# A change to a kernel

A Trainium2 kernel in raw Bass. Each change is traced through the code before it is run; then its result is given, and at the end why.

## The inputs

From the reference program:

~~~python
kernel_name = 'mk_recurrent_d1_jaxref_r8_89405d'
_drawn_inputs = setup_inputs
def setup_inputs(seed: int=0):
    np.random.seed(seed)
    _w = jnp.asarray
    def _L0_attn_setup():
        import jax, jax.numpy as jnp
        import numpy as np
        D = 128
        H = 16
        DH = D // H
        key = jax.random.key(seed)
        ks = jax.random.split(key, 7)
        s = 0.02
        return {'z': jax.random.normal(ks[0], (8, 128, D), dtype=jnp.float32), 'ln_w': jnp.ones((D,), dtype=jnp.float32), 'ln_b': jnp.zeros((D,), dtype=jnp.float32), 'W_qkv': jax.random.normal(ks[1], (D, 3 * D), dtype=jnp.float32) * s, 'b_qkv': jnp.zeros((3 * D,), dtype=jnp.float32), 'W_proj': jax.random.normal(ks[2], (D, D), dtype=jnp.float32) * s, 'b_proj': jnp.zeros((D,), dtype=jnp.float32)}
    _L0_attn_in = _L0_attn_setup()
    def _L0_ffn_setup():
        import jax, jax.numpy as jnp
        import numpy as np
        from jax import lax
        D = 128
        H = 512
        E = 8
        TOPK = 2
        key = jax.random.key(seed)
        ks = jax.random.split(key, 7)
        s = 0.02
        return {'x': jax.random.normal(ks[0], (2, 256, D), dtype=jnp.float32), 'W1': jax.random.normal(ks[1], (E, D, H), dtype=jnp.float32) * s, 'b1': jnp.zeros((E, H), dtype=jnp.float32), 'W2': jax.random.normal(ks[2], (E, H, D), dtype=jnp.float32) * s, 'b2': jnp.zeros((E, D), dtype=jnp.float32), 'Wr': jax.random.normal(ks[3], (D, E), dtype=jnp.float32) * s, 'br': jnp.zeros((E,), dtype=jnp.float32)}
    _L0_ffn_in = _L0_ffn_setup()
    _d = {'L0_attn_z': _L0_attn_in['z'], 'L0_attn_ln_w': _L0_attn_in['ln_w'], 'L0_attn_ln_b': _L0_attn_in['ln_b'], 'L0_attn_W_qkv': _L0_attn_in['W_qkv'], 'L0_attn_b_qkv': _L0_attn_in['b_qkv'], 'L0_attn_W_proj': _L0_attn_in['W_proj'], 'L0_attn_b_proj': _L0_attn_in['b_proj'], 'L0_ffn_W1': _L0_ffn_in['W1'], 'L0_ffn_b1': _L0_ffn_in['b1'], 'L0_ffn_W2': _L0_ffn_in['W2'], 'L0_ffn_b2': _L0_ffn_in['b2'], 'L0_ffn_Wr': _L0_ffn_in['Wr'], 'L0_ffn_br': _L0_ffn_in['br']}
    _x0 = _d['L0_attn_z']
    _d['L0_attn_z'] = jax.random.normal(jax.random.fold_in(jax.random.key(seed), 1), (4, 1024, 128), dtype=_x0.dtype)
    del _x0
    return _d
def setup_inputs(seed=0):
    import zlib
    import numpy as np
    out = dict(_drawn_inputs(seed))
    spreads = {'L0_attn_ln_w': (1.0, 0.6),
     'L0_attn_ln_b': (0.0, 0.8),
     'L0_attn_b_qkv': (0.0, 0.8),
     'L0_attn_b_proj': (0.0, 0.8),
     'L0_ffn_b1': (0.0, 0.8),
     'L0_ffn_b2': (0.0, 0.1),
     'L0_ffn_br': (0.0, 0.1)}
    factors = {'L0_attn_W_qkv': 8.0, 'L0_attn_W_proj': 8.0, 'L0_ffn_W1': 2.961, 'L0_ffn_W2': 2.671}
    for name, (base, spread) in spreads.items():
        noise = np.random.default_rng([zlib.crc32(name.encode()), seed]).standard_normal(out[name].shape)
        drawn = base * np.exp(spread * noise) if base else spread * noise
        out[name] = jnp.asarray(drawn.astype(out[name].dtype))
    for name, factor in factors.items():
        out[name] = (out[name] * factor).astype(out[name].dtype)
    return out
~~~

## The kernel

This version passes the check below. Parts that the changes do not touch are left out, as marked.

~~~python
from contextlib import ExitStack
import concourse.bass as bass
from concourse import mybir
ALU = mybir.AluOpType
ACT = mybir.ActivationFunctionType
AX = mybir.AxisListType
F32 = mybir.dt.float32
F32R = mybir.dt.float32r
BF16 = mybir.dt.bfloat16
I32 = mybir.dt.int32
P = 128
TG = 512
TT = TG // P
PARTS = 3
QROWS = 96
SROWS = QROWS + PARTS
VC = 32
# ... lines 18 to 32 left out
def run_slots(slots, *plans):
    for s in slots:
        for plan, shift in plans:
            for step in plan.get(s + shift, []):
                step()
def attention_and_experts(nc, x, ln_w, ln_b, w_qkv, b_qkv, w_proj, b_proj, w1, b1, w2, b2, w_r, b_r, out):
    B, N, D = x.shape
    E, _, HID = w1.shape
    H = 16
    DH = D // H
    SCALE = float(DH) ** -0.5
    NG = B * N // TG
    HC = HID // P
    HT = E * HC
    KT = N // P
    NT = N // P
    NHEAD = B * H
    HB = 4
    RAW = 8
    NIT = NHEAD // HB
    LAG = 6
    assert D == P and N % TG == 0 and N // TG == 2 and HID % P == 0
    x_g = x.rearrange("b (g t p) d -> (b g) p t d", p=P, t=TT)
    out_g = out.rearrange("b (g t p) d -> (b g) p t d", p=P, t=TT)
    q_dram = nc.dram_tensor("q_parts_dram", (B, D, PARTS, N), BF16, kind="Internal").ap()
    k_dram = nc.dram_tensor("k_parts_dram", (PARTS, B, D, PARTS, N), BF16, kind="Internal").ap()
    w_dram = nc.dram_tensor("expert_w_dram", (NG, TT, E, P), F32, kind="Internal").ap()
    m_dram = nc.dram_tensor("neg_max_dram", (HB, PARTS * NT, P), BF16, kind="Internal").ap()
    q_rows = q_dram.rearrange("b r i t -> (b r i) t")
    k_rows = k_dram.rearrange("j b r i t -> j (b r i) t")
    with ExitStack() as ctx:
# ... lines 64 to 67 left out
        xh = sb("xn_t_hi", [P, NG, TG], F32R)
        xl = sb("xn_t_lo", [P, NG, TG], F32R)
        ffn = sb("ffn_t", [P, NG, TG])
        v_sb = sb("v_sb", [P, B * KT, D])
        q_st = sb("q_stack", [P, HB, N], BF16)
        k_st = sb("k_stack", [P, HB, N], BF16)
        ident = sb("ident", [P, P])
        ident_b = sb("ident_b", [P, P], BF16)
        cols = sb("cols", [P, 64])
        zero8 = sb("zero8", [P, NT])
        mx = sb("neg_max", [P, HB, NT])
        nm = sb("neg_max_rest", [P, HB, NT])
        nmp = sb("neg_max_parts", [P, HB, PARTS, NT], BF16)
# ... lines 81 to 86 left out
        wbc = fs("expert_w_bc", [P, E, TG])
        hh = fs("h_hi", [P, 4, TG], F32R)
        hl = fs("h_lo", [P, 4, TG], F32R)
        h32 = fs("h_full", [P, 2, TG])
        prod = fs("prod", [P, 2, TG])
        acc = fs("acc", [P, TG])
        xz = fs("xz", [P, TT, D])
        xnT = fs("xn_t", [P, TG])
        znT = fs("zn_t", [P, TG])
        qkf = fs("qk_full", [P, 2, TG])
        qkp = fs("qk_parts", [P, 2, PARTS, TG], BF16)
# ... lines 98 to 103 left out
        nwt = fs("newton", [P, 4, TT])
        guess = fs("guess", [P, TT], I32)
        lg = fs("logits", [P, TT, E])
        top = fs("top8", [P, TT, 8])
        rt = fs("router", [P, 6, TT, E])
        rs = fs("router_sum", [P, 2, TT])
        wT = fs("w_t", [TT * E, P])
        rows = acc[0:48, 0:P]
        nmT = wT[0:PARTS * NT, :].bitcast(BF16).rearrange("k (s p) -> k s p", s=2)
# ... lines 113 to 116 left out
        p_sb = ats("p_ring", [P, 4, N])
        v_st = ats("v_stack", [P, HB, KT, VC])
        wp_sb = ats("wp_sb", [P, D])
        o_sb = ats("o_sb", [P, 2, TG])
        o9 = ats("o_sum", [P, 2, NT, DH + 1])
        rden = ats("rden", [P, 2, NT])
        msa = ats("msa", [P, B * NT, D])
        msaT = ats("msa_t", [P, 2, TG])
        y1 = ats("y1", [P, 2, TG])
        y2 = ats("y2", [P, 2, TG])
        x_out = ats("x_out", [P, 2, TT, D])
        att_ctx.close()
        psum = ctx.enter_context(nc.psum_tensor("psum", [P, 8 * TG], F32))
# ... lines 130 to 136 stand in the diff
        def col(i):
            return cols[:, i:i + 1]
        s = {}
        def S(name):
            if name not in s:
# ... lines 142 to 148 stand in the diff
            S(name)
        s_wbc = [sem(f"s_wbc{e}") for e in range(E)]
        def wait(eng, name, it, per, k):
            if isinstance(it, int):
                if it * per + k > 0:
                    eng.wait_ge(S(name), it * per + k)
            else:
                eng.wait_ge(S(name), it * per + k)
# ... lines 157 to 162 left out
        def G(t, g):
            return t[:, g, :] if isinstance(g, int) else t[:, bass.ds(g, 1), :].rearrange("p a t -> p (a t)")
        block = ctx.enter_context(nc.Block())
        def expert_phase(eng, experts, pre, first=None, extra=None):
            full = range(HT)
            def body(g, carry=True):
                plans = [(pre(g + 1), 0), (experts(g), 0)]
                if isinstance(g, int) and g == 0:
                    plans.insert(0, (first or {}, 0))
                if carry:
                    plans.insert(0, (experts(g - 1), HT))
                run_slots(full, *plans)
            body(0, carry=False)
            with eng.Fori(1, NG - 1) as g:
                body(g)
            last = NG - 1
            run_slots(full, (experts(last - 1), HT), (extra or {}, 0), (experts(last), 0))
            run_slots(range(LAG), (extra or {}, HT), (experts(last), HT))
        QP_ST = 6 * 16
# ... lines 182 to 191 left out
        def sp_load_x(sp, g):
            def step():
                wait(sp, "t2", g, 1, 0)
                src = x_g[g] if isinstance(g, int) else x_g[bass.ds(g, 1)].rearrange("a p t d -> (a p) t d")
                sp.dma_start(xz[:, :, :], src).then_inc(S("x"), 16)
            return step
        def sp_pre(sp, g):
            b, half = (g // 2, g % 2)
            def store_w():
                wait(sp, "wT", g, 1, 1)
                dst = w_dram[g] if isinstance(g, int) else w_dram[bass.ds(g, 1)].rearrange("a t e p -> (a t) e p")
                sp.dma_start(dst.rearrange("t e p -> (t e) p"), wT[:, :]).then_inc(S("w_st"), 16)
            def cut(t, bb):
                return t[bb] if isinstance(bb, int) else t[bass.ds(bb, 1)].rearrange("a r i t -> (a r) i t")
            def store_q():
                wait(sp, "qp", g, 2, 1)
                sp.dma_start(cut(q_dram, b)[:, :, tok(half)], qkp[:, 0, :, :]).then_inc(S("qp_st"), 16)
            def store_k():
                wait(sp, "qp", g, 2, 2)
                for j in range(PARTS):
                    dst = cut(k_dram[j], b)[:, :, tok(half)]
                    sp.dma_start(dst[:, 0:PARTS - j, :], qkp[:, 1, j:PARTS, :]).then_inc(S("qp_st"), 16)
                    if j:
                        sp.dma_start(dst[:, PARTS - j:PARTS, :], qkp[:, 1, 0:j, :]).then_inc(S("qp_st"), 16)
            def tok(hf):
                return slice(hf * TG, (hf + 1) * TG) if isinstance(hf, int) else bass.ds(hf * TG, TG)
            return [store_w], [store_q, store_k]
        def sp_wbc(sp, g, e):
            def step():
                if e == 0:
                    wait(sp, "w_st", g, 16, 16)
                wait(sp, "stt", g, E, e + 1 - E)
                src = w_dram[g, :, e, :] if isinstance(g, int) else \
                    w_dram[bass.ds(g, 1), :, e, :].rearrange("a t p -> (a t) p")
                sp.dma_start(wbc[:, e, :].rearrange("p (t c) -> p t c", t=TT), src.partition_broadcast(P))\
                    .then_inc(s_wbc[e], 16)
            return step
        def sp_stage(sp, n, u):
            r0 = n * (DH * PARTS)
            def rows_of(t):
                return t[r0:r0 + DH * PARTS, :] if isinstance(n, int) else t[bass.ds(r0, DH * PARTS), :]
            for j in range(PARTS):
                lo = j * DH * PARTS
                sp.dma_start(q_st[lo:lo + DH * PARTS, u, :], rows_of(q_rows)).then_inc(S(f"st{u}"), 16)
                sp.dma_start(k_st[lo:lo + DH * PARTS, u, :], rows_of(k_rows[j])).then_inc(S(f"st{u}"), 16)
        def sp_att(sp, it, last):
            for u in range(HB):
                m = u + 1
                if not (last and m >= HB):
                    slot, mit = m % HB, it + m // HB
                    wait(sp, "mTc", mit, HB, slot + 1)
                    sp.dma_start(m_dram[slot], nmT[:, slot % 2, :]).then_inc(S("m_st"), 16)
                    wait(sp, "m_st", mit, HB * 16, (slot + 1) * 16)
                    sp.dma_start(q_st[QROWS:SROWS, slot, :],
                                 m_dram[slot].rearrange("(i t) c -> i (t c)", i=PARTS)).then_inc(S(f"m_ld{slot}"), 16)
                if not last:
                    wait(sp, "S", it, HB * 2 * KT, (u + 1) * 2 * KT)
                    sp_stage(sp, (it + 1) * HB + u, u)
        @block.sync
        def _(sp):
            sp_load_x(sp, 0)()
            for r0, r1, src in ((0, HT, b1.rearrange("e (c p) -> (e c) p", p=P)), (HT, HT + E, b2),
# ... lines 254 to 257 left out
                sp.dma_start(rows[r0:r1, :], src).then_inc(S("rows"), 16)
# ... lines 259 to 277 left out
            def body(g):
# ... lines 279 to 282 left out
                if not (isinstance(g, int) and g == NG - 1):
# ... lines 284 to 286 left out
            with sp.Fori(1, NG - 1) as g:
                body(g)
            sp.wait_ge(S("zeros"), 4)
            sp.wait_ge(S("qp_st"), (NG - 1) * QP_ST)
            for u in range(HB):
                sp_stage(sp, u, u)
            body(NG - 1)
            sp.wait_ge(S("qp_st"), NG * QP_ST)
            sp.wait_ge(S("mTc"), 1)
            sp.dma_start(m_dram[0], nmT[:, 0, :]).then_inc(S("m_st"), 16)
            sp.wait_ge(S("m_st"), 16)
            sp.dma_start(q_st[QROWS:SROWS, 0, :], m_dram[0].rearrange("(i t) c -> i (t c)", i=PARTS))\
                .then_inc(S("m_ld0"), 16)
            sp.wait_ge(S("m2"), NG * HT)
            sp.dma_start(wp_sb[:, :], w_proj).then_inc(S("wp"), 16)
            sp_att(sp, 0, False)
            with sp.Fori(1, NIT - 1) as it:
                sp_att(sp, it, False)
            sp_att(sp, NIT - 1, True)
            for g in range(NG):
# ... lines 307 to 312 left out
            for g in (NG - 2, NG - 1):
                wait(sp, "ty", 0, 0, g + 1)
                sp.dma_start(out_g[g], x_out[:, g % 2, :, :]).then_inc(S(f"out{g % 2}"), 16)
            for k in (0, 1):
                sp.wait_ge(S(f"out{k}"), 16 * (NG // 2))
            sp.wait_ge(S("qp_st"), NG * QP_ST)
            sp.wait_ge(S("w_st"), NG * 16)
            sp.wait_ge(S("m_st"), NHEAD * 16)
        @block.gpsimd
        def _(pool):
            for n, t in enumerate((ident, ident_b)):
                pool.memset(t[:, :], 0.0).then_inc(S("pool"), 1)
                pool.wait_ge(S("pool"), n + 1)
                pool.affine_select(out=t[:, :], in_=t[:, :], compare_op=ALU.not_equal, fill=1.0, base=0,
                                   pattern=[[-1, P]], channel_multiplier=1).then_inc(S("ident"), 1)
            ch = Chain(pool, S("apool"))
# ... lines 329 to 335 stand in the diff
                def third(w):
                    def step():
                        wait(pool, "p1", g, 2, w + 1)
# ... lines 339 to 345 stand in the diff
                a, r = mx[:, u, :], nm[:, u, :]
                p = [nmp[:, u, i, :] for i in range(PARTS)]
                ch.mark(pool.tensor_tensor(p[0], a, zero8[:, :], ALU.add))
                ch.sync()
                ch.mark(pool.tensor_tensor(r, a, p[0], ALU.subtract))
# ... lines 351 to 354 left out
            def newton(g, k):
                def step():
                    y, hv, a = (nwt[:, i, :] for i in (1, 2, 3))
                    wait(pool, "guess", g, 2, k)
                    for n in range(NEWTON):
                        ch.mark(pool.tensor_tensor(a, y, y, ALU.mult))
                        ch.sync()
                        ch.mark(pool.tensor_tensor(a, a, hv, ALU.mult))
                        ch.sync()
                        ch.mark(pool.tensor_scalar(a, a, 1.5, None, ALU.add))
                        if n < NEWTON - 1:
                            ch.sync()
                            ch.mark(pool.tensor_tensor(y, y, a, ALU.mult))
                            ch.sync()
                    ch.end()
                    pool.tensor_tensor(y, y, a, ALU.mult).then_inc(S("nwt"), 1)
                return step
            def experts(g):
                def add(e):
                    def step():
                        wait(pool, "stt", g, E, e + 1)
                        if e > 1:
                            wait(pool, "acc", g, E - 1, e - 1)
                        pool.tensor_tensor(acc[:, :], acc[:, :], prod[:, e % 2, :], ALU.add).then_inc(S("acc"), 1)
                    return step
                return {4 * e + 7: [add(e)] for e in range(1, E - 1)}
            run_slots(range(HT), (pre(0), 0))
            expert_phase(pool, experts, pre,
                         first={n - 3: [lambda n=n: weights_lo(pool, n)] for n in range(RAW, 2 * E)},
                         extra={17: [lambda: neg_parts(0, 0)], HT + 1: [lambda: neg_parts(0, 1)]})
            pool.wait_ge(S("m2"), NG * HT)
            pool.memset(v_st[:, :, :, DH + 1:VC], 0.0).then_inc(S("vinit"), 1)
            pool.memset(v_st[:, :, :, DH:DH + 1], 1.0).then_inc(S("vinit"), 1)
            def stage_v(it, u):
                b, h = it // (H // HB), (it % (H // HB)) * HB + u
                wait(pool, "PV", it, HB * KT // 2, (u + 1 - HB) * KT // 2)
                if isinstance(b, int):
                    src = v_sb[:, b * KT:(b + 1) * KT, h * DH:(h + 1) * DH]
                else:
                    src = v_sb[:, bass.ds(b * KT, KT), bass.ds(h * DH, DH)]
                pool.tensor_copy(v_st[:, u, :, 0:DH], src).then_inc(S("vst"), 1)
            def att(it, first, last):
                for u in range(HB):
                    if not (first and u == 0):
# ... lines 399 to 402 left out
                    elif not last:
                        neg_parts(it + 1, m - HB)
            pool.wait_ge(S("vd"), NG)
            stage_v(0, 0)
            att(0, True, False)
            with pool.Fori(1, NIT - 1) as it:
                att(it, False, False)
            att(NIT - 1, False, True)
        @block.scalar
        def _(act):
            act.wait_ge(S("cols_t"), 1)
            act.activation(cols[:, 0:NROW], b7[:, 0:NROW], ACT.Copy).then_inc(S("cols"), 1)
# ... lines 415 to 419 left out
            def pre(g):
                def x_t():
                    wait(act, "t1", g, 1, 1)
                    wait(act, "xl", g, 1, 0)
                    wait(act, "lg", g, 1, 0)
                    act.activation(xnT[:, :], b5[:, :], ACT.Copy).then_inc(S("xnT"), 1)
                def z_t():
                    if isinstance(g, int) and g == 0:
                        act.wait_ge(S("cols"), 1)
                    wait(act, "t2", g, 1, 1)
                    wait(act, "v", g, 1, 0)
                    act.activation(znT[:, :], b6[:, :], ACT.Identity, scale=col(C_LNW), bias=col(C_LNB))\
                        .then_inc(S("znT"), 1)
# ... lines 433 to 441 stand in the diff
                def tanh():
                    wait(act, "dlt", g, 1, 1)
                    act.activation(rt[:, 1, :, :], rt[:, 0, :, :], ACT.Tanh, scale=0.5).then_inc(S("th"), 1)
                def w_t():
# ... lines 446 to 452 stand in the diff
                        wait(act, "h", g, HT, i + 1)
                        wait(act, "m2", g, HT, i - 3)
                        e, c = i // HC, i % HC
                        act.activation(hh[:, i % 4, :], bank[i % 2][:, :], ACT.Gelu, bias=col(C_B1 + i))\
                            .then_inc(S("hh"), 1)
                        wait(act, "hl", g, HT, i - 1)
                        act.activation(h32[:, i % 2, :], bank[i % 2][:, :], ACT.Gelu, bias=col(C_B1 + i))\
# ... lines 460 to 466 stand in the diff
            def hi(ns):
# ... lines 468 to 474 stand in the diff
                act.activation(o_sb[:, u % 2, :], b6[:, :], ACT.Copy).then_inc(S("oe"), 1)
            def att(it, first, last):
                for u in range(HB):
                    for i in range(2 * KT):
                        kt, a = i // 2, i % 2
# ... lines 480 to 486 stand in the diff
                                o_copy(it, u - 1)
                            elif not first:
                                o_copy(it - 1, HB - 1)
                        if i == 5:
                            if u + 1 < HB:
                                neg_max_t(it, u + 1)
                            elif not last:
                                neg_max_t(it + 1, 0)
            att(0, True, False)
            with act.Fori(1, NIT - 1) as it:
                att(it, False, False)
            att(NIT - 1, False, True)
            o_copy(NIT - 1, HB - 1)
            for g in range(NG):
# ... lines 501 to 504 left out
                act.activation(msaT[:, k, :], bank[k][:, :], ACT.Copy).then_inc(S("tmc"), 1)
        @block.tensor
        def _(pe):
            pe.wait_ge(S("ident"), 2)
            pe.wait_ge(S("rows"), 6 * 16)
            pe.transpose(b7[:, 0:NROW], rows[0:NROW, :], ident[0:NROW, 0:NROW]).then_inc(S("cols_t"), 1)
            pe.wait_ge(S("const"), 4 * 16)
            def pre(g):
                def t1():
                    wait(pe, "xn", g, 1, 1)
                    wait(pe, "qf", g, 1, 0)
                    for t in range(TT):
                        m = pe.transpose(b5[:, t * P:(t + 1) * P], xz[:, t, :], ident[:, :])
                    m.then_inc(S("t1"), 1)
                def t2():
                    wait(pe, "zn", g, 1, 1)
                    wait(pe, "kf", g, 1, 0)
                    for t in range(TT):
                        m = pe.transpose(b6[:, t * P:(t + 1) * P], xz[:, t, :], ident[:, :])
                    m.then_inc(S("t2"), 1)
                def logits():
                    wait(pe, "xnT", g, 1, 1)
                    if isinstance(g, int) and g == 0:
                        pe.wait_ge(S("cols"), 1)
                    wait(pe, "vd", g, 1, 0)
                    for t in range(TT):
                        m = pe.matmul(b7[:, t * E:(t + 1) * E], xnT[:, t * P:(t + 1) * P], wr_sb[:, :],
                                      start=True, stop=True)
                    m.then_inc(S("lg"), 1)
                def qk():
                    wait(pe, "znT", g, 1, 1)
                    pe.matmul(b5[:, :], wqkv_sb[:, 0:D], znT[:, :], start=True, stop=True).then_inc(S("q"), 1)
                    pe.matmul(b6[:, :], wqkv_sb[:, D:2 * D], znT[:, :], start=True, stop=True).then_inc(S("k"), 1)
                def w_t():
                    wait(pe, "w", g, 1, 1)
                    pe.transpose(b7[0:TT * E, 0:P], rt[:, 5, :, :].rearrange("p t e -> p (t e)"), ident[:, :])\
                        .then_inc(S("wt"), 1)
                def v():
                    wait(pe, "wT", g, 1, 1)
                    for t in range(TT):
# ... lines 545 to 551 stand in the diff
                        if i == 0:
                            wait(pe, "xl", g, 1, 1)
                        if isinstance(g, int) and g == 0 and i % HC == 0:
                            n = 2 * (i // HC) + 2
                            pe.wait_ge(S("w_lo_v" if n <= RAW else "w_lo_p"), n if n <= RAW else n - RAW)
                        wait(pe, "h32", g, HT, i - 1)
                        e, c = i // HC, i % HC
                        o = bank[i % 2][:, :]
                        ws = slice(c * P, (c + 1) * P)
                        pe.matmul(o, w1h[:, e, ws], G(xh, g), start=True, stop=False)
                        pe.matmul(o, w1l[:, e, ws], G(xh, g), start=False, stop=False)
                        pe.matmul(o, w1h[:, e, ws], G(xl, g), start=False, stop=True).then_inc(S("h"), 1)
                    return step
                def down(i):
                    def step():
                        e, c = i // HC, i % HC
                        if c == 0:
                            wait(pe, "stt", g, E, e - 1)
                        o = bank[2 + e % 2][:, :]
                        ws = slice(c * D, (c + 1) * D)
                        wait(pe, "hh", g, HT, i + 1)
                        pe.matmul(o, w2h[:, e, ws], hh[:, i % 4, :], start=(c == 0), stop=False)
                        pe.matmul(o, w2l[:, e, ws], hh[:, i % 4, :], start=False, stop=False)
                        wait(pe, "hl", g, HT, i + 1)
                        pe.matmul(o, w2h[:, e, ws], hl[:, i % 4, :], start=False, stop=(c == HC - 1))\
                            .then_inc(S("m2"), 1)
                    return step
                plan = {i: [up(i)] for i in range(HT)}
                for i in range(HT):
                    plan.setdefault(i + 2, []).append(down(i))
                return plan
            def max_scores(it, u, t, early=False):
                if t == 0:
                    wait(pe, f"st{u}", it, 96, 96)
                wait(pe, "R", it, HB * NT, u * NT + t - (not early))
                first = 4 if early else 2 + 2 * (t % 2)
                for c in range(2):
# ... lines 589 to 609 stand in the diff
                    wait(pe, "vst", it, HB, u + 1)
                    wait(pe, "oe", it, HB, u)
                wait(pe, "P", it, HB * 2 * KT, u * 2 * KT + 4 * m + 4)
                for g4 in range(4):
                    kt, a = 2 * m + g4 // 2, g4 % 2
                    mm = pe.matmul(b6[VC * g4:VC * (g4 + 1), :], v_st[:, u, kt, :],
# ... lines 616 to 629 stand in the diff
                    prev = (it, u - 1) if u else (it - 1, HB - 1)
                    has_prev = not (first and u == 0)
                    wait(pe, f"m_ld{u}", it, 16, 16)
                    for j in range(KT // 2):
                        def heads_max(t):
                            if u + 2 < HB:
                                max_scores(it, u + 2, t)
# ... lines 637 to 655 stand in the diff
            pe.wait_ge(S("stt"), NG * E)
            pe.wait_ge(S("h32"), NG * HT)
            pe.wait_ge(S("kf"), NG)
            pe.wait_ge(S("vd"), NG)
            pe.wait_ge(S("R"), 2 * NT)
            att(0, True, False)
            with pe.Fori(1, NIT - 1) as it:
# ... lines 663 to 669 stand in the diff
                    m = pe.transpose(bank[g % 2][:, t * P:(t + 1) * P], msa[:, g * TT + t, :], ident[:, :])
                m.then_inc(S("tm"), 1)
            def project(g):
                if g == 0:
                    pe.wait_ge(S("wp"), 16)
                wait(pe, "tmc", 0, 0, g + 1)
                wait(pe, "y", 0, 0, g - 1)
                pe.matmul(bank[2 + g % 2][:, :], wp_sb[:, :], msaT[:, g % 2, :], start=True, stop=True)\
                    .then_inc(S("tp"), 1)
            def y_turn(g):
                wait(pe, "yg", 0, 0, g + 1)
                wait(pe, "ty", 0, 0, g - 1)
                for t in range(TT):
                    m = pe.transpose(bank[4 + g % 2][:, t * P:(t + 1) * P], y2[:, g % 2, t * P:(t + 1) * P],
                                     ident[:, :])
                m.then_inc(S("tt"), 1)
            pe.wait_ge(S("msa"), NHEAD)
            for g in range(NG + 2):
                if g < NG:
                    msa_turn(g)
                if 1 <= g <= NG:
# ... lines 691 to 694 left out
        def _(dve):
            dve.memset(q_st[64:P, :, :], 0.0).then_inc(S("zeros"), 1)
            dve.memset(k_st[64:QROWS, :, :], 0.0).then_inc(S("zeros"), 1)
            dve.memset(k_st[QROWS:P, :, :], 1.0).then_inc(S("zeros"), 1)
            dve.memset(zero8[:, :], 0.0).then_inc(S("zeros"), 1)
            ch = Chain(dve, S("dve"))
            def guess_rsqrt(k):
                def step():
                    v, y, hv = (nwt[:, i, :] for i in range(3))
                    ch.mark(dve.tensor_scalar(v, mv[:, :, 1], EPS, None, ALU.add))
                    ch.sync()
                    ch.mark(dve.tensor_scalar(guess[:, :], v.bitcast(I32), 1, None, ALU.logical_shift_right))
                    ch.mark(dve.tensor_scalar(hv, v, -0.5, None, ALU.mult))
                    ch.sync()
                    dve.tensor_scalar(y.bitcast(I32), guess[:, :], -1.0, float(RSQRT_GUESS), ALU.mult, ALU.add)\
                        .then_inc(S("guess"), 1)
                return step
            def spread(t0, t1):
                def step():
                    for t in range(t0, t1):
                        i = dve.bn_stats(st1[:, t, :], xz[:, t, :])
                    ch.mark(i)
                return step
# ... lines 718 to 723 left out
            def pre(g):
# ... lines 725 to 728 left out
                def normalise(done):
                    def step():
                        wait(dve, "nwt", g, 2, 1 if done == "xn" else 2)
                        if done == "zn":
                            wait(dve, "t1", g, 1, 1)
                        for t in range(TT):
                            i = dve.tensor_scalar(xz[:, t, :], xz[:, t, :], mv[:, t, 0:1], nwt[:, 1, t:t + 1],
                                                  ALU.subtract, ALU.mult)
                        i.then_inc(S(done), 1)
                    return step
                def high_x():
                    wait(dve, "xnT", g, 1, 1)
                    dve.tensor_copy(G(xh, g), xnT[:, :]).then_inc(S("xh"), 1)
                def low_x():
                    wait(dve, "xh", g, 1, 1)
                    dve.tensor_tensor(G(xl, g), xnT[:, :], G(xh, g).bitcast(F32), ALU.subtract)\
                        .then_inc(S("xl"), 1)
                def router_top():
                    wait(dve, "lg", g, 1, 1)
                    ch.mark(dve.tensor_tensor(lg[:, :, :], b7[:, 0:TT * E].rearrange("p (t e) -> p t e", e=E),
                                              br_bc[:, :].unsqueeze(1).broadcast_to([P, TT, E]), ALU.add))
                    ch.sync()
                    for t in range(TT):
                        i = dve.max(top[:, t, :], lg[:, t, :])
                    ch.mark(i)
                    ch.sync()
                    dve.tensor_tensor(rt[:, 0, :, :], lg[:, :, :], top[:, :, 0:1].broadcast_to([P, TT, E]),
                                      ALU.subtract).then_inc(S("dlt"), 1)
                    ch.mark(dve.tensor_tensor(rt[:, 2, :, :], lg[:, :, :], top[:, :, 1:2].broadcast_to([P, TT, E]),
                                              ALU.is_ge))
                def router_weights():
                    wait(dve, "th", g, 1, 1)
# ... lines 761 to 766 left out
                def router_sum():
# ... lines 768 to 770 left out
                    ch.mark(dve.tensor_reduce(rs[:, 0, :], rt[:, 3, :, :], AX.X, ALU.add))
                    ch.sync()
                    ch.mark(dve.reciprocal(rs[:, 1, :], rs[:, 0, :]))
                def router_done():
                    ch.end()
                    wait(dve, "wt", g, 1, 0)
# ... lines 777 to 782 stand in the diff
                        dve.tensor_copy(qkp[:, w, 1, :], qkf[:, w, :]).then_inc(S("p1"), 1)
                    return step
                def values():
                    wait(dve, "v", g, 1, 1)
                    dst = v_sb[:, g * TT:(g + 1) * TT, :] if isinstance(g, int) else v_sb[:, bass.ds(g * TT, TT), :]
                    dve.tensor_tensor(dst, b7[:, :].rearrange("p (t d) -> p t d", d=D),
                                      bv_bc[:, :].unsqueeze(1).broadcast_to([P, TT, D]), ALU.add)\
                        .then_inc(S("vd"), 1)
# ... lines 791 to 798 stand in the diff
                        wait(dve, "h32", g, HT, i + 1)
                        wait(dve, "m2", g, HT, i - 3)
                        dve.tensor_tensor(hl[:, i % 4, :], h32[:, i % 2, :], hh[:, i % 4, :].bitcast(F32),
                                          ALU.subtract).then_inc(S("hl"), 1)
                    return step
                def combine(e):
                    def step():
                        wait(dve, "m2", g, HT, (e + 1) * HC)
                        if isinstance(g, int):
                            dve.wait_ge(s_wbc[e], 16 * (g + 1))
                        else:
                            dve.wait_ge(s_wbc[e], 16 * g + 16)
                        if e == 0:
                            wait(dve, "acc", g, E - 1, 0)
                        if e > 2:
                            wait(dve, "acc", g, E - 1, e - 2)
                        dst = prod[:, e % 2, :] if e else acc[:, :]
                        dve.scalar_tensor_tensor(dst, bank[2 + e % 2][:, :], col(C_B2 + e), wbc[:, e, :],
                                                 ALU.add, ALU.mult).then_inc(S("stt"), 1)
                    return step
# ... lines 819 to 824 left out
                for i in range(HT):
                    plan.setdefault(i, []).append(low_h(i))
                return plan
            def row_max(it, u, t, early=False):
                wait(dve, "M", it, HB * NT, u * NT + t + 1)
                pair = psum[:, 4 * TG:6 * TG] if early else wide_banks[t % 2]
                dve.tensor_reduce(mx[:, u, t:t + 1], pair, AX.X, ALU.max, negate=True).then_inc(S("R"), 1)
            def lo(ns):
                return [lambda n=n: weights_lo(dve, n) for n in ns]
            def early(u, t):
                return lambda: row_max(0, u, t, early=True)
            run_slots(range(HT), (pre(0), 0), ({12: lo(range(2)), 14: lo([2]), 17: lo([3]), 21: lo(range(4, RAW))}, 0))
# ... lines 837 to 843 stand in the diff
                i.then_inc(S("os"), 1)
                wait(dve, "os", it, HB, u + 1)
                dve.reciprocal(rden[:, u % 2, :], o9[:, u % 2, :, DH]).then_inc(S("rd"), 1)
                wait(dve, "rd", it, HB, u + 1)
                b, h = it // (H // HB), (it % (H // HB)) * HB + u
                dst = msa[:, b * NT:(b + 1) * NT, h * DH:(h + 1) * DH] if isinstance(it, int) else \
                    msa[:, bass.ds(b * NT, NT), bass.ds(h * DH, DH)]
                dve.tensor_tensor(dst, o9[:, u % 2, :, 0:DH], rden[:, u % 2, :].unsqueeze(2)
                                  .broadcast_to([P, NT, DH]), ALU.mult).then_inc(S("msa"), 1)
            def att(it, first, last):
                for u in range(HB):
                    for t in range(NT):
# ... lines 856 to 858 left out
                        elif not last:
                            row_max(it + 1, m - HB, t)
                        if t == 5 and not (first and u == 0):
                            head_out(*((it, u - 1) if u else (it - 1, HB - 1)))
            att(0, True, False)
            with dve.Fori(1, NIT - 1) as it:
                att(it, False, False)
            att(NIT - 1, False, True)
            head_out(NIT - 1, HB - 1)
            def gated(g):
                k = g % 2
                wait(dve, "tp", 0, 0, g + 1)
                dve.scalar_tensor_tensor(y1[:, k, :], bank[2 + k][:, :], col(C_BP), xh[:, g, :].bitcast(F32),
# ... lines 872 to 874 left out
                dve.tensor_tensor(y2[:, k, :], y1[:, k, :], xl[:, g, :].bitcast(F32), ALU.add).then_inc(S("ya"), 1)
# ... lines 876 to 878 left out
            def finish(g):
# ... lines 880 to 883 left out
                dve.tensor_tensor(dst, bank[4 + k][:, :].rearrange("p (t d) -> p t d", d=D), dst, ALU.add)\
                    .then_inc(S("ty"), 1)
            for g in range(NG + 1):
                if g < NG:
# ... lines 888 to 892 left out
def kernel(**inputs):
# ... lines 894 to 899 left out
    for name in _INS:
        a = _np.ascontiguousarray(inputs[name])
        arrays[f"in_{name}_dram"] = a
        args.append(nc.dram_tensor(f"in_{name}_dram", a.shape, _mybir.dt.from_np(a.dtype), kind="ExternalInput").ap())
    shape = inputs["L0_attn_z"].shape
    args.append(nc.dram_tensor("out_0_dram", shape, _mybir.dt.float32, kind="ExternalOutput").ap())
# ... lines 906 to 908 left out
~~~

## The check

Each version is built for the chip and then run in the instruction-level simulator with its race detector on. The run must end, and the outputs must be finite and agree with the reference within bounds. A version can fail by a data race, a semaphore race, a deadlock, NaN or inf, wrong values, a read of memory that it has not written, or a refusal by the build. The simulator fills memory that was never written with NaN and refuses most reads of bytes that still belong to an earlier tile. The race detector takes semaphore waits and drains, with what follows from them, as order. Queue order serves between TensorE's matmuls and transposes, except in the row-tile case below; on another engine it does not order a compute instruction's write after an earlier compute instruction's read, whatever the distance. It also counts as data races, when nothing orders them, two engines on one PSUM bank and 32-partition quadrant, reads included; two matmuls from different row tiles of one tiling mode into one bank and quadrant; and two Pool instructions in which different Q7 cores both read or both write the same 16 partitions, the cores being counted from each operand's start partition. A wait on an engine's compute instruction covers its earlier compute instructions. Most reads of SBUF or PSUM bytes last written under another tensor's name are refused, padding included.

## Change 1, to the kernel above

~~~diff
--- before.py
+++ after.py
@@ -130,7 +130,13 @@
         bank = [psum[:, i * TG:(i + 1) * TG] for i in range(8)]
         wide_banks = [psum[:, (2 + 2 * i) * TG:(4 + 2 * i) * TG] for i in range(2)]
         b5, b6, b7 = bank[5], bank[6], bank[7]
-        m_tr = b7[0:PARTS * NT, 0:P // 2].bitcast(BF16)
+        ring = [bank[0], bank[1], bank[7]]
+        RING = [("P", i) for i in range(2 * KT)]
+        RING.insert(RING.index(("P", 6)), ("mTc", 0))
+        RING.insert(RING.index(("P", 10)), ("os", 0))
+        assert len(RING) % len(ring) == 0
+        def ring_bank(name, i=0):
+            return ring[RING.index((name, i)) % len(ring)]
         C_B1, C_B2 = 0, HT
         C_LNW, C_LNB, C_BQ, C_BK, C_BP = (HT + E + i for i in range(5))
         NROW = HT + E + 5
@@ -142,7 +148,7 @@
                 s[name] = sem("s_" + name)
             return s[name]
         for name in ("const w_raw0 w_raw1 w_raw2 w_raw3 w_raw4 w_raw5 w_raw6 w_raw7 w_hi w_lo_v w_lo_p guess nwt rows ident zeros cols_t cols x xn zn t1 t2 "
-                     "xnT znT xh xl lg dlt th w wt wT w_st qp_st q k v qf kf r1 p1 qp vd "
+                     "xnT znT xh xl lg dlt th w wt wT w_st qp_st q k v qf kf p0 r1 p1 qp vd "
                      "h hh h32 hl m2 stt acc gate dve pool "
                      "S P PV M R nmp mT mTc m_st m_ld0 m_ld1 m_ld2 m_ld3 st0 st1 st2 st3 vst oe ot os msa "
                      "wp adve apool tm tmc tp y ya yg tt ty rd tx0 tx1 out0 out1 vinit tdve").split():
@@ -329,7 +335,7 @@
             def pre(g):
                 def rest(w):
                     def step():
-                        wait(pool, ("qf", "kf")[w], g, 1, 1)
+                        wait(pool, "p0", g, 2, w + 1)
                         pool.tensor_tensor(qkf[:, w, :], qkf[:, w, :], qkp[:, w, 0, :], ALU.subtract)\
                             .then_inc(S("r1"), 1)
                     return step
@@ -339,7 +345,7 @@
                         pool.tensor_tensor(qkp[:, w, 2, :], qkf[:, w, :], qkp[:, w, 1, :], ALU.subtract)\
                             .then_inc(S("qp"), 1)
                     return step
-                return {4: [newton(g, 1)], 12: [newton(g, 2)], 22: [rest(0)], 23: [rest(1)],
+                return {4: [newton(g, 1)], 12: [newton(g, 2)], 23: [rest(0)], 24: [rest(1)],
                         27: [third(0)], 28: [third(1)]}
             def neg_parts(it, u):
                 wait(pool, "R", it, HB * NT, (u + 1) * NT)
@@ -433,9 +439,8 @@
                 def qk(w):
                     def step():
                         wait(act, ("q", "k")[w], g, 1, 1)
-                        wait(act, "qp_st", g, QP_ST, 0)
+                        wait(act, "qp", g, 2, w - 1)
                         bk, bias = ((b5, C_BQ), (b6, C_BK))[w]
-                        act.activation(qkp[:, w, 0, :], bk[:, :], ACT.Identity, bias=col(bias))
                         act.activation(qkf[:, w, :], bk[:, :], ACT.Identity, bias=col(bias))\
                             .then_inc(S(("qf", "kf")[w]), 1)
                     return step
@@ -446,7 +451,7 @@
                     wait(act, "wt", g, 1, 1)
                     wait(act, "w_st", g, 16, 0)
                     act.activation(wT[:, :], b7[0:TT * E, 0:P], ACT.Copy).then_inc(S("wT"), 1)
-                return {9: [x_t], 16: [tanh], 17: [z_t], 20: [qk(0)], 21: [qk(1)], 23: [w_t]}
+                return {9: [x_t], 15: [tanh], 18: [z_t], 21: [qk(0)], 22: [qk(1)], 24: [w_t]}
             def experts(g):
                 def gelu(i):
                     def step():
@@ -460,7 +465,8 @@
                             .then_inc(S("h32"), 1)
                     return step
                 return {i: [gelu(i)] for i in range(HT)}
-            def neg_max_t(it, u):
+            def neg_max_t(it, u, early=False):
+                m_tr = (b7 if early else ring_bank("mTc"))[0:PARTS * NT, 0:P // 2].bitcast(BF16)
                 wait(act, "mT", it, HB, u + 1)
                 wait(act, "m_st", it, HB * 16, (u - 1) * 16)
                 act.activation(nmT[:, u % 2, :], m_tr, ACT.Copy).then_inc(S("mTc"), 1)
@@ -468,7 +474,7 @@
                 return [lambda n=n: weights_hi(n) for n in ns]
             run_slots(range(HT), (pre(0), 0), ({9: hi(range(2)), 12: hi(range(2, RAW))}, 0))
             expert_phase(act, experts, pre, first={n - RAW: hi([n]) for n in range(RAW, 2 * E)},
-                         extra={20: [lambda: (wait(act, "w_st", NG, 16, 0), neg_max_t(0, 0))]})
+                         extra={20: [lambda: (wait(act, "w_st", NG, 16, 0), neg_max_t(0, 0, early=True))]})
             def o_copy(it, u):
                 wait(act, "PV", it, HB * KT // 2, (u + 1) * KT // 2)
                 wait(act, "ot", it, HB, u - 1)
@@ -480,7 +486,7 @@
                         wait(act, "S", it, HB * 2 * KT, u * 2 * KT + i + 1)
                         if i % 4 == 0:
                             wait(act, "PV", it, HB * KT // 2, u * KT // 2 + kt // 2 - 1)
-                        act.activation(p_sb[:, kt % 4, a * TG:(a + 1) * TG], bank[i % 2][:, :], ACT.Exp,
+                        act.activation(p_sb[:, kt % 4, a * TG:(a + 1) * TG], ring_bank("P", i)[:, :], ACT.Exp,
                                        scale=SCALE).then_inc(S("P"), 1)
                         if i == 2:
                             if u:
@@ -545,7 +551,7 @@
                         m = pe.matmul(b7[:, t * P:(t + 1) * P], znT[:, t * P:(t + 1) * P], wqkv_sb[:, 2 * D:3 * D],
                                       start=True, stop=True)
                     m.then_inc(S("v"), 1)
-                return {8: [t1], 11: [logits], 16: [t2], 19: [qk], 22: [w_t], 25: [v]}
+                return {8: [t1], 11: [logits], 17: [t2], 20: [qk], 22: [w_t], 26: [v]}
             def experts(g):
                 def up(i):
                     def step():
@@ -589,21 +595,33 @@
                     m = pe.matmul(bank[first + c][:, :], q_st[0:QROWS, u, t * P:(t + 1) * P],
                                   k_st[0:QROWS, u, c * TG:(c + 1) * TG], start=True, stop=True)
                 m.then_inc(S("M"), 1)
-            def m_t(it, u):
+            def ring_free(it, u, what):
+                at = RING.index(what) - len(ring)
+                name, i = RING[at]
+                u -= at < 0
+                if name == "P":
+                    wait(pe, "P", it, HB * 2 * KT, u * 2 * KT + i + 1)
+                elif name == "mTc":
+                    wait(pe, "mTc", it, HB, u + 2)
+                else:
+                    wait(pe, "os", it, HB, u)
+            def m_t(it, u, early=False):
                 wait(pe, "nmp", it, HB, u + 1)
-                wait(pe, "os", it, HB, u - 2)
+                if not early:
+                    ring_free(it, u - 1, ("mTc", 0))
+                m_tr = (b7 if early else ring_bank("mTc"))[0:PARTS * NT, 0:P // 2].bitcast(BF16)
                 pe.transpose(m_tr, nmp[:, u, :, :].rearrange("p i t -> p (i t)"), ident_b[:, :])\
                     .then_inc(S("mT"), 1)
             def early(u, t):
                 return lambda: max_scores(0, u, t, early=True)
             beside = {2 * n + 1: [early(n // NT, n % NT)] for n in range(2 * NT)}
-            beside[19].append(lambda: m_t(0, 0))
+            beside[19].append(lambda: m_t(0, 0, early=True))
             run_slots(range(HT), (pre(0), 0))
             expert_phase(pe, experts, pre, extra=beside)
             def scores(it, u, i):
                 kt, a = i // 2, i % 2
-                wait(pe, "P", it, HB * 2 * KT, u * 2 * KT + i - 1)
-                pe.matmul(bank[i % 2][:, :], k_st[0:SROWS, u, kt * P:(kt + 1) * P],
+                ring_free(it, u, ("P", i))
+                pe.matmul(ring_bank("P", i)[:, :], k_st[0:SROWS, u, kt * P:(kt + 1) * P],
                           q_st[0:SROWS, u, a * TG:(a + 1) * TG], start=True, stop=True).then_inc(S("S"), 1)
             def pv(it, u, m):
                 if m == 0:
@@ -616,14 +634,11 @@
                                    p_sb[:, kt % 4, a * TG:(a + 1) * TG],
                                    start=(m == 0), stop=(m == KT // 2 - 1), skip_group_check=True)
                 mm.then_inc(S("PV"), 1)
-            def o_t(it, u, last_head=False):
+            def o_t(it, u):
                 wait(pe, "oe", it, HB, u + 1)
-                if last_head:
-                    wait(pe, "os", it, HB, u)
-                else:
-                    wait(pe, "mTc", it, HB, u + 3)
+                ring_free(it, u + 1, ("os", 0))
                 for j in range(TT):
-                    m = pe.transpose(b7[:, j * P:(j + 1) * P], o_sb[:, u % 2, j * P:(j + 1) * P], ident[:, :])
+                    m = pe.transpose(ring_bank("os")[:, j * P:(j + 1) * P], o_sb[:, u % 2, j * P:(j + 1) * P], ident[:, :])
                 m.then_inc(S("ot"), 1)
             def att(it, first, last):
                 for u in range(HB):
@@ -637,19 +652,19 @@
                             elif not last:
                                 max_scores(it + 1, u + 2 - HB, t)
                         scores(it, u, 4 * j)
-                        if j == 1:
-                            if u + 1 < HB:
-                                m_t(it, u + 1)
-                            elif not last:
-                                m_t(it + 1, 0)
                         heads_max(2 * j)
                         scores(it, u, 4 * j + 1)
                         if j:
                             pv(it, u, j - 1)
                         elif has_prev:
                             pv(*prev, KT // 2 - 1)
+                        if j == 1:
+                            if u + 1 < HB:
+                                m_t(it, u + 1)
+                            elif not last:
+                                m_t(it + 1, 0)
                         if j == 2 and has_prev:
-                            o_t(*prev, last_head=(last and u == HB - 1))
+                            o_t(*prev)
                         scores(it, u, 4 * j + 2)
                         heads_max(2 * j + 1)
                         scores(it, u, 4 * j + 3)
@@ -663,7 +678,7 @@
                 att(it, False, False)
             att(NIT - 1, False, True)
             pv(NIT - 1, HB - 1, KT // 2 - 1)
-            o_t(NIT - 1, HB - 1, last_head=True)
+            o_t(NIT - 1, HB - 1)
             def msa_turn(g):
                 wait(pe, "tmc", 0, 0, g - 1)
                 for t in range(TT):
@@ -777,6 +792,12 @@
                     dve.tensor_tensor(rt[:, 5, :, :], rt[:, 3, :, :],
                                       rs[:, 1, :].unsqueeze(2).broadcast_to([P, TT, E]), ALU.mult)\
                         .then_inc(S("w"), 1)
+                def first(w):
+                    def step():
+                        wait(dve, ("qf", "kf")[w], g, 1, 1)
+                        wait(dve, "qp_st", g, QP_ST, 0)
+                        dve.tensor_copy(qkp[:, w, 0, :], qkf[:, w, :]).then_inc(S("p0"), 1)
+                    return step
                 def second(w):
                     def step():
                         wait(dve, "r1", g, 2, w + 1)
@@ -791,8 +812,8 @@
                 return {0: [x_here, spread(0, 2)], 1: [spread(2, 4)], 2: [moments], 3: [guess_rsqrt(1)],
                         7: [normalise("xn")], 8: [z_here, spread(0, 2)], 9: [spread(2, 4)], 10: [moments],
                         11: [guess_rsqrt(2), high_x], 12: [low_x], 14: [router_top], 15: [normalise("zn")],
-                        18: [router_weights], 19: [router_sum], 20: [router_done],
-                        25: [second(0)], 26: [second(1)], 27: [values]}
+                        17: [router_weights], 18: [router_sum], 19: [router_done],
+                        22: [first(0)], 23: [first(1)], 26: [second(0)], 27: [second(1)], 29: [values]}
             def experts(g):
                 def low_h(i):
                     def step():
@@ -837,7 +858,7 @@
             expert_phase(dve, experts, pre, extra={2 * n + 2: [early(n // NT, n % NT)] for n in range(2 * NT)})
             def head_out(it, u):
                 wait(dve, "ot", it, HB, u + 1)
-                turned = b7[:, :].rearrange("p (j k a r) -> p a j r k", k=2, a=2, r=VC)
+                turned = ring_bank("os")[:, :].rearrange("p (j k a r) -> p a j r k", k=2, a=2, r=VC)
                 for a in range(2):
                     i = dve.tensor_reduce(o9[:, u % 2, a * TT:(a + 1) * TT, :], turned[:, a, :, 0:DH + 1, :],
                                           AX.X, ALU.add)
~~~

### Trace

**Step 1. Hunks in order.**
- `ring`, `RING`, `ring_bank`: banks 0, 1, 7 become a three-slot ring for score tiles, the max transpose and the output transpose.
- Semaphore `p0` added.
- Pool `rest` waits `p0`; moves to slots 23, 24.
- ACT `qk`: the write of `qkp[:, w, 0, :]` goes; the `qp_st` wait becomes `qp`; slots shift.
- ACT `neg_max_t` gains `early`; it reads `b7` early, else `ring_bank("mTc")`. The Exp reads `ring_bank("P", i)`.
- PE `pre` slots shift.
- PE `ring_free` is new; `m_t`, `scores`, `o_t` use it; `last_head` is gone.
- PE `att`: `m_t` moves after `scores(4*j+1)` and `pv`. The final `o_t` loses its flag.
- DVE `first(w)` is new, slots shift, and `head_out` reads `ring_bank("os")`.

**Step 2. The ring laid out.** Inserting ("mTc",0) before P6, then ("os",0) before P10, gives positions: P0–P5 at 0–5, mTc at 6, P6–P9 at 7–10, os at 11, P10–P15 at 12–17. Length is 18, and 18 % 3 = 0, so the assert holds. Ring index 0 holds P0, P3, mTc, P8, P10, P13. Index 1 holds P1, P4, P6, P9, P11, P14. Index 2 (bank 7) holds P2, P5, P7, os, P12, P15. Both sides call the same `ring_bank`, so banks agree between writer and reader.

**Step 3. q/k parts in the expert phase.** Does each access have an order? ACT writes `qkf[:, w]` after `wait(act, "qp", g, 2, w - 1)`. For w=0 that is 2g-1, the count after the previous group's third(0); for w=1 it is 2g. The earlier Pool reads are covered. DVE `first` waits `qf`/`kf` at g+1 and `qp_st` at g*QP_ST, so the stores of the old `qkp` have landed. Pool `rest` overwrites `qkf` after `p0` reaches 2g+w+1, hence after the DVE read. `second` follows `r1` and `third` follows `p1`, so a store waiting on `qp` is ordered after all three parts. The new `tensor_copy` is SBUF to SBUF, fp32 to bf16, the same kind that `second` already issues.

**Step 4. Slot shifts.** Can the new slots block each other? PE t2 (17) needs `zn` from DVE 15; ACT z_t (18) needs t2; PE qk (20) needs ACT 18; ACT qk (21, 22) needs PE 20; DVE first (22, 23) needs ACT; Pool rest is 23, 24; DVE second is 26, 27; Pool third is 27, 28. Likewise tanh (15) follows router_top (14), router_weights (17) follows tanh, router_done is 19, PE w_t is 22, ACT w_t is 24, PE v is 26, DVE values is 29. Every producer sits in an earlier slot, and gelu(i) only needs up(i) of the same or an earlier slot. The combine slots and SP order are in left-out lines; nothing printed closes a cycle.

**Step 5. Entering attention.** Head 0 now writes bank 7 at P2. `ring_free(0, 0, ("P", 2))` has at = -1, so the count is -16+16 = 0 and no wait is emitted. Could ACT still be reading the early transpose in `b7`? PE first waits `m_ld0` at 16; SP issues that load after `m_st`, which follows `mTc` ≥ 1, the end of the ACT read. The `values` read is covered by `pe.wait_ge(S("vd"), NG)`, and banks 0 and 1 by the `h32` wait. Bank 7 is free.

**Step 6. A middle head, it=5, u=1.** P0: at = -3, name P13, u becomes 0, count 5*64+0+14 = 334, which is the Exp of P13 of the previous head. P3 waits P0's Exp. `m_t(5, 2)` calls `ring_free(5, 1, mTc)`: at = 3, P3, count 320+16+4. P6 waits P4, P7 waits P5. P8: at = 6, mTc, count 5*4+3 = 23; the max transpose of head (5,2) is number 20+3, so this matches. `o_t(5, 0)` calls `ring_free(5, 1, os)`: at = 8, P7, count 320+16+8. P12: at = 11, os, count 5*4+1 = 21, the os of head (5,0). P15: at = 14, P12. The order P5, `m_t`, `o_t`-after-P9 in `att` matches the ring. A middle head is sound, with PE and ACT never in one bank together.

At an iteration boundary, `m_t(it+1, 0)` calls `ring_free(it+1, -1, ...)`: count (it+1)*64-16+4 = it*64+52, P3 of head 3. This is right also for a register `it`.

**Step 7. The last head.** What does P8 wait for when no next head exists? `scores(NIT-1, 3, 8)` runs `ring_free(15, 3, ("P", 8))`. With B = 4, H = 16: NHEAD = 64, HB = 4, NIT = 16. The entry is at = 9-3 = 6, `("mTc", 0)`, so

`wait(pe, "mTc", it, HB, u + 2)` gives 15*4+5 = 65.

The increments of `mTc` come only from `neg_max_t`. One is early for (0,0). In `att`, each u<3 adds one, and u=3 adds one through `elif not last: neg_max_t(it + 1, 0)`. Iterations 0 to 14 add 4 each, 60; iteration 15 runs with last=True and adds 3. Total 1+60+3 = 64. Nothing raises the semaphore to 65, and PE equally skips `m_t` there. `ring_free` has no knowledge of `last`, and this wait is in PE's own program order with nothing past it able to help.

PE therefore stops before P8 of head 63. ACT then waits on `S` for P8, DVE and SP wait behind them, and the program cannot end.

**Step 8. The drain after the loop.** `o_t(NIT-1, HB-1)` calls `ring_free(15, 4, os)`: P7, count 15*64+4*16+8 = 1032. `P` totals 64*16 = 1024. This second wait is also unreachable; the removed `last_head` branch waited `os` at an attainable count instead. It sits after the stop of step 7.

**Step 9. Anything met earlier?** DVE's two reduces of bank 7 finish before `os` increments, since `i.then_inc` is on the last and a wait on an engine's compute instruction covers its earlier compute instructions. PE's P12 then waits `os`. Score groups use one matmul with start=True into a bank whose earlier content is already read, so the clearing of written bits that the Trainium skill's PSUM page describes for a first matmul harms nothing. All ring matmuls start at partition 0. No race was found ahead of the stop.

**Step 10. Forecast.** The unreachable `mTc` ≥ 65 in the last head is certain on every schedule, and the unreachable `P` ≥ 1032 backs it up. Earlier phases look ordered. The expected first failure is a hang.

Verdict before the run: it deadlocks (chance of passing: 3 in 100).

### Result

The version deadlocked.

~~~text
DeadlockException: Deadlock detected!
simulate(): machine quiescent with 35 timeline(s) still parked — deadlock:
  core 0 I-2361: parked on SemWait { wait: SyncWait { sync_type: semaphore, id: 156, ant_name: Some("s_S"), wait_mode: sem_ge_imm, wait_value: Some(1017), wait_reg: None }, receive_overhead_ns: 4 }
  core 0 I-4772: parked on SemWait { wait: SyncWait { sync_type: semaphore, id: 163, ant_name: Some("s_mTc"), wait_mode: sem_ge_imm, wait_value: Some(65), wait_reg: None }, receive_overhead_ns: 29 }
  core 0 I-498: parked on SemWait { wait: SyncWait { sync_type: semaphore, id: 188, ant_name: Some("s_ty"), wait_mode: sem_ge_imm, wait_value: Some(1), wait_reg: None }, receive_overhead_ns: 0 }
  core 0 I-6150: parked on SemWait { wait: SyncWait { sync_type: semaphore, id: 175, ant_name: Some("s_ot"), wait_mode: sem_ge_imm, wait_value: Some(63), wait_reg: None }, receive_overhead_ns: 7 }
[cut]
~~~

## Trying a fix

Step 7 found it: `s_mTc` ≥ 65 is PE's wait before P8 of head 63, with 64 increments available. ACT's `s_S` 1017, DVE's `s_ot` 63 and SP's `s_ty` 1 stand behind it; the rest is cut. Step 8's drain wait needs mending too.

~~~diff
--- before.py
+++ after.py
@@ -598,4 +598,9 @@
             def ring_free(it, u, what):
                 at = RING.index(what) - len(ring)
+                head = it * HB + u if isinstance(it, int) else 0
+                if head == NHEAD:
+                    at = -1
+                elif head == NHEAD - 1 and RING[at][0] == "mTc":
+                    at -= len(ring)
                 name, i = RING[at]
                 u -= at < 0
~~~

P8 of head 63 now waits for Exp P3, count 1012, the bank's real last reader. The drain's `o_t` waits for P15, count 15*64 + 3*16 + 16 = 1024, which ACT reaches. Every other head keeps its waits, and register iterations never enter the new branches. Head 0's P12 has no `os` wait, but P11's wait on Exp P9 covers P7. The remaining risk is a fault in the tail that the hang hid; a pass is likely. Chance of passing: 91 in 100.

The patched version passed the check.

The run confirms that the patched program ends with agreeing outputs and no race; it was not run on a chip. The patch cures both unreachable waits and gives up no part of the change or overlap. Both substituted counts are already implied: P7's earlier wait for P5's Exp covers P3, and the last `pv` waits for `P` at 1024. The run tested the two branches only together.

## Why change 1 failed

A wait above the total of its semaphore's increments never ends; this is arithmetic from the code. The last head skips `neg_max_t` through `elif not last:`, so its ring has no `("mTc", 0)` tenant, while `ring_free` still asked for one.

In the first kernel the same skip stood, but `scores` waited only on `P`, and `last_head` spared `o_t` its `mTc` wait. A chip would hang too (not run): the Trainium skill's page on debugging hangs lists unsatisfiable semaphore waits as a cause.

The trace in hindsight. The forecast of a hang was right. Step 7 decided it, and the run stopped there. Step 8's second fault was never reached in that run; the patched version replaces its count as well. One clause of step 4 is false: gelu(i) does not need only up(i), since it also waits on `m2` (i - 3) and `hl` (i - 1); down(i-4) and low_h(i-2), both in slot i-2, raise these, so the step's conclusion stands. Step 4 left the SP order and combine slots open, as it said; the park in head 63 shows that both earlier phases ran through. Steps 6 and 9 leave out head 0, where P12's `os` count is 0 and emits no wait; P11's earlier wait on the Exp of P9 orders it, and the patched version still rests on that.

To carry over. When a change derives each wait from the previous tenant of a rotating bank, compare every emitted count, for the first and last heads and the drain, with the increments that can arrive before the wait must end, since optional tenants are skipped there. Where the count falls to zero and no wait is emitted, find the wait that orders the reuse instead.
